# Deeper buffering of the final layernorm-and-residual stage, with part of its statistics work moved between engines

A Trainium2 kernel in raw Bass, reviewed for correctness before it was run.

## The reference

~~~python
import numpy as np
import jax
import jax.numpy as jnp
def _softmax(x, axis=-1):
    return jax.nn.softmax(x, axis=axis)
def _gelu(x):
    return jax.nn.gelu(x, approximate=True)
def _silu(x):
    return jax.nn.silu(x)
def _sigmoid(x):
    return jax.nn.sigmoid(x)
def _layernorm(x, axis=-1, eps=1e-05):
    m = jnp.mean(x, axis=axis, keepdims=True)
    v = jnp.var(x, axis=axis, keepdims=True)
    return (x - m) / jnp.sqrt(v + eps)
def _scatter_add(tgt, idx, src, axis=0):
    return tgt.at[idx].add(src)
def _segment_sum(src, seg, n):
    return jax.ops.segment_sum(src, seg, n)
kernel_name = 'mk_sandwich_d1_jaxref_r4_669de5'
def setup_inputs(seed: int=0):
    np.random.seed(seed)
    _w = jnp.asarray
    def _L0_attn_setup():
        import jax, jax.numpy as jnp
        import numpy as np
        NUM_HEADS = 16
        key = jax.random.key(seed)
        ks = jax.random.split(key, 5)
        B, N, C = (4, 512, 256)
        s = 0.02
        return {'x': jax.random.normal(ks[0], (B, N, C), jnp.float32), 'w_qkv': jax.random.normal(ks[1], (C, 3 * C), jnp.float32) * s, 'b_qkv': jnp.zeros((3 * C,), jnp.float32), 'w_proj': jax.random.normal(ks[2], (C, C), jnp.float32) * s, 'b_proj': jnp.zeros((C,), jnp.float32)}
    _L0_attn_in = _L0_attn_setup()
    def _L0_ffn_setup():
        import math
        import jax, jax.numpy as jnp
        import numpy as np
        B, S, H, BOT, RD, N, K = (4, 512, 256, 128, 48, 1024, 8)
        key = jax.random.key(seed)
        ks = jax.random.split(key, 12)
        hidden_states = jax.random.normal(ks[0], (B, S, H), jnp.float32)
        q_proj_w = jax.random.normal(ks[1], (BOT, H), jnp.float32) * (1.0 / math.sqrt(H))
        router_w = jax.random.normal(ks[2], (RD, BOT), jnp.float32) * (1.0 / math.sqrt(BOT))
        aux_keys = jax.random.normal(ks[3], (N, BOT), jnp.float32) * 0.01
        aux_values = jax.random.normal(ks[4], (N, H), jnp.float32) * 0.02
        reliability_mask = jax.random.uniform(ks[5], (N,), jnp.float32)
        unc_w1 = jax.random.normal(ks[6], (H // 4, H), jnp.float32) * (1.0 / math.sqrt(H))
        unc_b1 = jnp.zeros((H // 4,), jnp.float32)
        unc_w2 = jax.random.normal(ks[7], (1, H // 4), jnp.float32) * 0.02
        unc_b2 = jnp.zeros((1,), jnp.float32)
        gate_w1 = jnp.asarray(0.5, jnp.float32)
        gate_bias = jnp.asarray(-1.0, jnp.float32)
        return {'hidden_states': hidden_states, 'q_proj_w': q_proj_w, 'router_w': router_w, 'aux_keys': aux_keys, 'aux_values': aux_values, 'reliability_mask': reliability_mask, 'unc_w1': unc_w1, 'unc_b1': unc_b1, 'unc_w2': unc_w2, 'unc_b2': unc_b2, 'gate_w1': gate_w1, 'gate_bias': gate_bias}
    _L0_ffn_in = _L0_ffn_setup()
    _d = {'L0_attn_x': _L0_attn_in['x'], 'L0_attn_w_qkv': _L0_attn_in['w_qkv'], 'L0_attn_b_qkv': _L0_attn_in['b_qkv'], 'L0_attn_w_proj': _L0_attn_in['w_proj'], 'L0_attn_b_proj': _L0_attn_in['b_proj'], 'L0_ffn_q_proj_w': _L0_ffn_in['q_proj_w'], 'L0_ffn_router_w': _L0_ffn_in['router_w'], 'L0_ffn_aux_keys': _L0_ffn_in['aux_keys'], 'L0_ffn_aux_values': _L0_ffn_in['aux_values'], 'L0_ffn_reliability_mask': _L0_ffn_in['reliability_mask'], 'L0_ffn_unc_w1': _L0_ffn_in['unc_w1'], 'L0_ffn_unc_b1': _L0_ffn_in['unc_b1'], 'L0_ffn_unc_w2': _L0_ffn_in['unc_w2'], 'L0_ffn_unc_b2': _L0_ffn_in['unc_b2'], 'L0_ffn_gate_w1': _L0_ffn_in['gate_w1'], 'L0_ffn_gate_bias': _L0_ffn_in['gate_bias']}
    _x0 = _d['L0_attn_x']
    _d['L0_attn_x'] = jax.random.normal(jax.random.fold_in(jax.random.key(seed), 1), (1, 4096, 256), dtype=_x0.dtype)
    del _x0
    return _d
def reference(L0_attn_x, L0_attn_w_qkv, L0_attn_b_qkv, L0_attn_w_proj, L0_attn_b_proj, L0_ffn_q_proj_w, L0_ffn_router_w, L0_ffn_aux_keys, L0_ffn_aux_values, L0_ffn_reliability_mask, L0_ffn_unc_w1, L0_ffn_unc_b1, L0_ffn_unc_w2, L0_ffn_unc_b2, L0_ffn_gate_w1, L0_ffn_gate_bias):
    def _L0_attn_ref(x, w_qkv, b_qkv, w_proj, b_proj):
        import jax, jax.numpy as jnp
        import numpy as np
        NUM_HEADS = 16
        B, N, C = x.shape
        H = NUM_HEADS
        D = C // H
        scale = D ** (-0.5)
        qkv = x @ w_qkv + b_qkv
        qkv = qkv.reshape(B, N, 3, H, D)
        q, k, v = (jnp.moveaxis(qkv, 2, 0)[i] for i in range(3))
        scores = jnp.einsum('bqhd,bkhd->bhqk', q.astype(jnp.float32), k.astype(jnp.float32)) * scale
        attn = jax.nn.softmax(scores, axis=-1).astype(q.dtype)
        out = jnp.einsum('bhqk,bkhd->bqhd', attn, v).reshape(B, N, C)
        return out @ w_proj + b_proj
    def _L0_ffn_ref(hidden_states, q_proj_w, router_w, aux_keys, aux_values, reliability_mask, unc_w1, unc_b1, unc_w2, unc_b2, gate_w1, gate_bias):
        import math
        import jax, jax.numpy as jnp
        import numpy as np
        B, S, H, BOT, RD, N, K = (4, 512, 256, 128, 48, 1024, 8)
        query = jnp.einsum('bsh,dh->bsd', hidden_states, q_proj_w)
        rq = jnp.einsum('bsd,rd->bsr', query, router_w)
        rk = jnp.einsum('nd,rd->nr', aux_keys, router_w)
        scores = jnp.einsum('bsr,nr->bsn', rq, rk) / math.sqrt(RD)
        scores = scores + reliability_mask[None, None, :]
        top_scores, top_idx = jax.lax.top_k(scores, K)
        mean = hidden_states.mean(axis=-1, keepdims=True)
        variance = ((hidden_states - mean) ** 2).mean(axis=-1)
        log_var = jnp.log1p(variance)
        normalized_var = log_var / (log_var.mean() + 1e-06)
        h1 = jax.nn.gelu(jnp.einsum('bsh,fh->bsf', hidden_states, unc_w1) + unc_b1, approximate=False)
        learned = (jnp.einsum('bsf,of->bso', h1, unc_w2) + unc_b2)[..., 0]
        uncertainty = jnp.clip(normalized_var * 0.5 + jax.nn.sigmoid(learned) * 2.5, 0.0, 5.0)
        gate = jax.nn.sigmoid(gate_w1 * uncertainty + gate_bias)
        w = jax.nn.softmax(top_scores, axis=-1)
        v = aux_values[top_idx]
        agg = jnp.einsum('bsk,bskh->bsh', w, v)
        out = hidden_states + gate[..., None] * agg
        return out
    x = L0_attn_x
    x = x + _layernorm(_L0_attn_ref(_layernorm(x, axis=-1), L0_attn_w_qkv, L0_attn_b_qkv, L0_attn_w_proj, L0_attn_b_proj), axis=-1)
    x = x + _layernorm(_L0_ffn_ref(_layernorm(x, axis=-1), L0_ffn_q_proj_w, L0_ffn_router_w, L0_ffn_aux_keys, L0_ffn_aux_values, L0_ffn_reliability_mask, L0_ffn_unc_w1, L0_ffn_unc_b1, L0_ffn_unc_w2, L0_ffn_unc_b2, L0_ffn_gate_w1, L0_ffn_gate_bias), axis=-1)
    return x
_drawn_inputs = setup_inputs
def setup_inputs(seed=0):
    import zlib
    import numpy as np
    out = dict(_drawn_inputs(seed))
    spreads = {'L0_attn_b_qkv': (0.0, 0.1), 'L0_attn_b_proj': (0.0, 0.1), 'L0_ffn_unc_b1': (0.0, 0.8)}
    factors = {'L0_attn_w_qkv': 5.034,
     'L0_ffn_q_proj_w': 8.0,
     'L0_ffn_router_w': 8.0,
     'L0_ffn_aux_keys': 8.0,
     'L0_ffn_aux_values': 8.0,
     'L0_ffn_unc_w1': 8.0,
     'L0_ffn_unc_w2': 8.0}
    for name, (base, spread) in spreads.items():
        noise = np.random.default_rng([zlib.crc32(name.encode()), seed]).standard_normal(out[name].shape)
        drawn = base * np.exp(spread * noise) if base else spread * noise
        out[name] = jnp.asarray(drawn.astype(out[name].dtype))
    for name, factor in factors.items():
        out[name] = (out[name] * factor).astype(out[name].dtype)
    return out
~~~

## The kernel before

This version passed the check below.

Parts that the change does not touch are left out, as marked.

~~~python
from contextlib import ExitStack
import concourse.bass as bass
from concourse import mybir
F32 = mybir.dt.float32
BF16 = mybir.dt.bfloat16
ALU = mybir.AluOpType
ACT = mybir.ActivationFunctionType
AX = mybir.AxisListType
P = 128
CH = 512
EPS = 1e-5
NB = 3
SLOT_Q = [0, 0, 1, 0, 1, 2]
SLOT_K = [0, 1, 0, 2, 1, 0]
TAKEN = -3.0e38
def sandwich_kernel(nc, x, w_qkv, b_qkv, w_proj, b_proj, q_proj_w, router_w, aux_keys, aux_values,
                    reliability_mask, unc_w1, unc_b1, unc_w2, unc_b2, gate_w1, gate_bias, out):
    _, T, C = x.shape
    H = 16
    D = C // H
    NT = T // P
    NC = T // CH
    TPC = CH // P
    CC = C // P
    BOT = q_proj_w.shape[0]
    RD = router_w.shape[0]
    N = aux_keys.shape[0]
    NV = N // P
    F1 = unc_w1.shape[0]
    SCALE = float(D) ** -0.5
    RSQ = float(RD) ** -0.5
    ROWS = 6 * D
    MROWS = 3
    KG = NT // 4
    AHEAD = 2
    ITS = H * NC
    W3_LOADS = 14
    MASKROW = 64
# ... lines 39 to 41 left out
    parts_dram = nc.dram_tensor("qk_parts", (2, 3, C, T), BF16, kind="Internal").ap()
    with ExitStack() as ctx:
        def sb(name, shape, dt=F32):
            return ctx.enter_context(nc.sbuf_tensor(name, shape, dt))
        def sem(name):
            return ctx.enter_context(nc.semaphore(name))
        ps = ctx.enter_context(nc.psum_tensor("ps", [P, 8, CH], F32))
# ... lines 49 to 51 left out
        work = sb("work", [P, 8192])
        q_raw = sb("q_raw", [P, NB * T // 2])
        k_raw = sb("k_raw", [P, NB * T // 2])
        v_head = sb("v_head", [P, NB, NT, 32])
# ... lines 56 to 70 left out
        lead = sb("lead", [P, 1])
        q_stack = q_raw[:, :].bitcast(BF16).rearrange("p (b t) -> p b t", b=NB)
        k_stack = k_raw[:, :].bitcast(BF16).rearrange("p (b t) -> p b t", b=NB)
        v_rows = v_all[:, :].rearrange("p (t c) -> p t c", c=C)
        xn = work[:, 0:1024].rearrange("p (t c) -> p t c", t=TPC)
        wqkv = work[:, 2048:3584].rearrange("p (k n) -> p k n", k=CC)
        qk_f32 = k_raw[:, 0:4 * CH].rearrange("p (g t) -> p g t", g=4)
        qk_rest = k_raw[:, 4 * CH:8 * CH].rearrange("p (g t) -> p g t", g=4)
        qk_part = q_raw[:, 0:6 * CH].bitcast(BF16).rearrange("p (g r t) -> p g r t", g=4, r=3)
        bv = work[:, 3584:4096].rearrange("p (a c) -> p a c", a=2)
        bqk = work[:, 4096:4100]
        xnT = attn[:, 0:NC * CC * CH].rearrange("p (c k t) -> p c k t", c=NC, k=CC)
        v_src = [work[:, 1024 * b:1024 * (b + 1)].rearrange("p (k t) -> p k t", k=CC) for b in range(2)]
        probs = work[:, :].rearrange("p (r j t) -> p r j t", r=4, j=4)
        v_head_flat = v_head[:, :, :, :].rearrange("p b t d -> p (b t d)")
        stage_a = v_head_flat[:, 1024:2048].rearrange("p (t c) -> p t c", t=TPC)
        aT = v_head_flat[:, 2048:3072].rearrange("p (k t) -> p k t", k=CC)
        y = work[:, 2048:3072].rearrange("p (t c) -> p t c", t=TPC)
        stage_h = work[:, 3072:4096].rearrange("p (t c) -> p t c", t=TPC)
        hT = work[:, 4096:5120].rearrange("p (k t) -> p k t", k=CC)
        queryT = work[:, 5120:5632]
        rqT = work[:, 5632:6144]
        g1T = work[:, 6144:6656]
        o2 = [work[:, 1024 * b:1024 * (b + 1)].rearrange("p (t c) -> p t c", t=TPC) for b in range(2)]
        res = [work[:, 1024 * (b + 2):1024 * (b + 3)].rearrange("p (t c) -> p t c", t=TPC) for b in range(2)]
        picked_flat = [q_raw[:, 1024 * (b + 2):1024 * (b + 3)] for b in range(2)]
        wts_flat = [k_raw[:, 1024 * b:1024 * (b + 1)] for b in range(2)]
        picked = [v.rearrange("p (a n) -> p a n", a=2) for v in picked_flat]
        wts = [v.rearrange("p (a n) -> p a n", a=2) for v in wts_flat]
        sc_bank = [4, 6]
        values = k_raw[:, 2048:4096].rearrange("p (v c) -> p v c", v=NV)
        rkT = k_raw[:, 4096:5120]
        wproj = k_raw[:, 5120:5632].rearrange("p (k n) -> p k n", k=CC)
        bproj = k_raw[:, 5632:6144].rearrange("p (a c) -> p a c", a=2)
        keys = q_raw[:, 2048:3072].rearrange("p (v c) -> p v c", v=NV)
        keysT = q_raw[:, 3072:4096]
        qpw = q_raw[:, 4096:4352]
        qpT = q_raw[:, 4352:4608].rearrange("p (k n) -> p k n", k=CC)
        routw = q_raw[:, 4608:4736]
        routT = q_raw[:, 4736:4736 + RD]
        u1w = q_raw[:, 4800:5056]
        u1T = q_raw[:, 5056:5184].rearrange("p (k n) -> p k n", k=CC)
        ones = q_raw[:, 5184:5312]
        small = q_raw[:, 5312:5376]
        u1b, u2w, u2b, gw, gb = (small[:, i:i + 1] for i in range(5))
        lvs, lvm, lvr = (small[:, i:i + 1] for i in range(5, 8))
        nbias, wsum, wrec = (small[:, i:i + TPC] for i in range(8, 8 + 3 * TPC, TPC))
        lv, learned, gate, gtmp = (q_raw[:, i:i + NT] for i in range(5376, 5376 + 4 * NT, NT))
        top8 = q_raw[:, 5504:5536].rearrange("p (i e) -> p i e", i=TPC)
        o_mv = q_raw[:, 5536:5552].rearrange("p (b t s) -> p b t s", b=2, s=2)
        o_rstd, o_nmean, o_shift = (q_raw[:, i:i + 8].rearrange("p (b t) -> p b t", b=2) for i in range(5552, 5576, 8))
        wT = q_raw[:, 0:1024].rearrange("p (v t) -> p v t", v=NV)
        wT2 = q_raw[:, 0:1024].rearrange("p (a n) -> p a n", a=2)
        attn_h = attn[:, 4 * D:].rearrange("p (h t d) -> p h t d", h=H, t=NT)
        def agg_tile(n):
            return attn_h[:, :, bass.ds(n, 1), :].rearrange("p h a d -> p (h a) d")
        x_in = [sem(f"x_in{c}") for c in range(3)]
        wqkv_in = sem("wqkv_in")
        w_in = sem("w_in")
        primed = sem("primed")
        consts = sem("consts")
        st_own = sem("st_own")
        st_done = sem("st_done")
        rstd_own = sem("rstd_own")
        rstd_done = sem("rstd_done")
        pool_own = sem("pool_own")
        xn_ready = sem("xn_ready")
        t_ready = sem("t_ready")
        xnT_ready = sem("xnT_ready")
        qk_ready = sem("qk_ready")
        f_ready = sem("f_ready")
        split_own = sem("split_own")
# ... lines 143 to 150 left out
        s_ready = sem("s_ready")
        exp_done = sem("exp_done")
        m_ready = sem("m_ready")
        max_used = sem("max_used")
        negmax_ready = sem("negmax_ready")
        nmparts_ready = sem("nmparts_ready")
        vhead_ready = sem("vhead_ready")
        pv_done = sem("pv_done")
        o_evac = sem("o_evac")
        comb_ready = sem("comb_ready")
        rinv_done = sem("rinv_done")
# ... lines 162 to 175 left out
        aT_ready = sem("aT_ready")
        y_psum = sem("y_psum")
        y_own = sem("y_own")
        y_evac = sem("y_evac")
# ... lines 180 to 195 left out
        picked_ready = sem("picked_ready")
        e_ready = sem("e_ready")
        w_sum = sem("w_sum")
        wr_ready = sem("wr_ready")
        wT_psum = sem("wT_psum")
        wT_ready = sem("wT_ready")
        agg_psum = sem("agg_psum")
        agg_ready = sem("agg_ready")
        lv_ready = sem("lv_ready")
        lv_own = sem("lv_own")
        lvt_ready = sem("lvt_ready")
        g_own = sem("g_own")
        g_e = sem("g_e")
        g_a = sem("g_a")
        o_own = sem("o_own")
        o_var = sem("o_var")
        o_rs = sem("o_rs")
        o_pow = sem("o_pow")
        z_ready = sem("z_ready")
        res_ready = sem("res_ready")
        out_done = [sem("out_done0"), sem("out_done1")]
        CREDIT = {exp_done: 2, max_used: 2, pv_done: 4, o_evac: 1, comb_used: 1, nmparts_ready: 1, negmax_ready: 1, res_ready: 2, mrow_ready: 1, y_psum: 1,
                  f_ready: 8, split_done: 4, v_evac: 2, v_ready: 4, aT_psum: 1, hT_psum: 1, y_evac: 2, e_ready: 2, wT_ready: 1,
                  agg_ready: 2, l_ready: 1, agg_psum: 1,
                  wT_psum: 2}
        block = ctx.enter_context(nc.Block())
        @block.sync
        def _(sp):
            for c in range(NC):
                sp.dma_start(x_sb[:, TPC * c:TPC * (c + 1), :], x_t[:, TPC * c:TPC * (c + 1), :]).then_inc(x_in[min(c, 2)], 16)
            with sp.Fori(0, NC) as c:
                for g in range(4):
                    sp.wait_ge(split_done, c * 4 + (g + 1 + CREDIT[split_done]))
                    dst = parts_dram[g // 2, :, (g % 2) * P:(g % 2 + 1) * P, bass.ds(c * CH, CH)]
                    sp.dma_start(dst.rearrange("r f t -> f r t"), qk_part[:, g, :, :]).then_inc(parts_out[g], 16)
            for g in range(4):
                sp.wait_ge(parts_out[g], 16 * (NC + 1))
            def load_stack(h, b):
                for s in range(6):
                    for stack, qk, part in ((k_stack, 1, SLOT_K[s]), (q_stack, 0, SLOT_Q[s])):
                        sp.dma_start(stack[D * s:D * (s + 1), b, 0:T], parts_dram[qk, part, bass.ds(h * D, D), :]
                                     ).then_inc(stack_in[b], 16)
            for b in range(NB):
                load_stack(b, b)
            with sp.Fori(1, H // NB) as r:
                for b in range(NB):
                    sp.wait_ge(pv_done, r * (NB * NC * KG) + ((b - 2) * NC * KG + CREDIT[pv_done]))
                    load_stack(r * NB + b, b)
            sp.wait_ge(pv_done, (H - 3) * NC * KG + CREDIT[pv_done])
            load_stack(H - 1, (H - 1) % NB)
            sp.wait_ge(pv_done, (ITS - NC) * KG + CREDIT[pv_done])
            sp.wait_ge(w3_init, 2)
            for dst, src in (
# ... lines 249 to 264 left out
            with sp.Fori(0, NC // 2) as c2:
                for b in range(2):
                    sp.wait_ge(res_ready, c2 * 2 + (b + 1 + CREDIT[res_ready]))
                    sp.dma_start(out_t[:, bass.ds(c2 * (2 * TPC) + b * TPC, TPC), :], res[b]).then_inc(out_done[b], 16)
            for b in range(2):
                sp.wait_ge(out_done[b], 16 * (NC // 2 + 1))
        @block.gpsimd
        def _(pool):
# ... lines 273 to 289 left out
            pool.sem_inc(primed, 1)
            def powers(n, own, rs):
                pool.sem_inc(pool_passed, 1)
                pool.tensor_scalar(veps[:, 0:TPC], mv[:, 0:TPC, 1], EPS, None, ALU.add).then_inc(own, 1)
                pool.wait_ge(own, n)
                pool.tensor_tensor(rstd[:, 0:TPC], veps[:, 0:TPC], minus_half[:, 0:TPC], ALU.pow).then_inc(rs, 1)
            def x_powers(c):
# ... lines 297 to 325 left out
            def copy_v(h, b):
                pool.tensor_copy(v_head[:, b, :, 0:D], v_rows[:, :, bass.ds(h * D, D)]).then_inc(vhead_ready, 1)
            with pool.Fori(0, NC) as c:
                for j in range(2):
                    pool.wait_ge(v_evac, c * 2 + (j + 1 + CREDIT[v_evac]))
                    pair = v_rows[:, bass.ds(c * TPC + 2 * j, 2), :]
                    pool.tensor_tensor(pair, pair, bv, ALU.add).then_inc(v_biased, 1)
            pool.wait_ge(v_biased, 2 * NC)
            copy_v(0, 0)
            def split_max(mi):
                pool.wait_ge(negmax_ready, mi + 1 + CREDIT[negmax_ready])
                pool.wait_ge(mrow_ready, mi + CREDIT[mrow_ready])
                pool.sem_inc(pool_passed, 1)
                pool.tensor_copy(nm_parts[:, :, 0], negmax[:, :]).then_inc(pool_own, 1)
# ... lines 340 to 347 left out
                pool.sem_inc(pool_passed, 1)
                pool.tensor_copy(nm_parts[:, :, 2], nm_rest[:, 1, :]).then_inc(nmparts_ready, 1)
            with pool.Fori(0, AHEAD) as c:
                split_max(c)
            with pool.Fori(0, H // NB) as r:
                for b in range(NB):
                    pool.wait_ge(pv_done, r * (NB * NC * KG) + (b * NC * KG + CREDIT[pv_done]))
                    pool.sem_inc(pool_passed, 1)
                    copy_v(r * NB + (b + 1), (b + 1) % NB)
                    with pool.Fori(0, NC) as c:
                        split_max(r * (NB * NC) + c + (b * NC + AHEAD))
            pool.wait_ge(pv_done, (ITS - NC) * KG + CREDIT[pv_done])
            pool.memset(rkT, 0.0).then_inc(w3_init, 1)
            pool.memset(ones, 1.0).then_inc(w3_init, 1)
            with pool.Fori(ITS - NC + AHEAD, ITS) as c:
                split_max(c)
            def stage_attn(c):
                pool.wait_ge(aT_psum, c + CREDIT[aT_psum])
                pool.sem_inc(pool_passed, 1)
                for i in range(TPC):
                    last = pool.tensor_copy(stage_a[:, i, :].rearrange("p (h d) -> p h d", h=H),
                                            attn_h[:, :, bass.ds(c * TPC + i, 1), :].rearrange("p h a d -> p (h a) d"))
                last.then_inc(stage_a_ready, 1)
            def block_powers(c):
# ... lines 372 to 374 left out
            def stage_block(c):
                pool.wait_ge(h_ready, c + 1)
                pool.wait_ge(hT_psum, c + CREDIT[hT_psum])
                pool.sem_inc(pool_passed, 1)
                pool.tensor_copy(stage_h, v_rows[:, bass.ds(c * TPC, TPC), :]).then_inc(stage_h_ready, 1)
            pool.wait_ge(comb_used, ITS - NC + AHEAD + 1 + CREDIT[comb_used])
            stage_attn(0)
            stage_attn(1)
            pool.wait_ge(comb_used, ITS + 1 + CREDIT[comb_used])
            pool.memset(rqT, 0.0).then_inc(w3_init, 1)
            pool.wait_ge(w3_init, 3)
            pool.memset(rqT[MASKROW:MASKROW + 1, :], 1.0).then_inc(w3_init, 1)
            pool.wait_ge(w3_init, 4)
            block_powers(0)
            stage_block(0)
            stage_attn(2)
            with pool.Fori(1, NC - 2) as c:
                block_powers(c)
                stage_block(c)
                stage_attn(c + 2)
            for c in range(NC - 2, NC):
                block_powers(c)
                stage_block(c)
            def result_powers(c, b):
                pool.wait_ge(o_var, c + 1)
                pool.sem_inc(pool_passed, 1)
                pool.tensor_scalar(veps[:, :], o_mv[:, b, :, 1], EPS, None, ALU.add).then_inc(o_pow, 1)
                pool.tensor_scalar(o_nmean[:, b, :], o_mv[:, b, :, 0], -1.0, None, ALU.mult).then_inc(o_pow, 1)
                pool.wait_ge(o_pow, c * 3 + 2)
                pool.tensor_tensor(o_rstd[:, b, :], veps[:, :], minus_half[:, :], ALU.pow).then_inc(o_pow, 1)
                pool.wait_ge(o_pow, c * 3 + 3)
                pool.tensor_tensor(o_shift[:, b, :], o_nmean[:, b, :], o_rstd[:, b, :], ALU.mult).then_inc(o_rs, 1)
            def add_result(c, b):
                pool.wait_ge(z_ready, c + 1)
                pool.wait_ge(out_done[b], (c - b) * 8 + 16)
                pool.sem_inc(pool_passed, 1)
                pool.tensor_tensor(res[b], o2[b], x_sb[:, bass.ds(c * TPC, TPC), :], ALU.add).then_inc(res_ready, 1)
            result_powers(0, 0)
            with pool.Fori(0, NC // 2 - 1) as c2:
                for b in range(2):
                    result_powers(c2 * 2 + (b + 1), 1 - b)
                    add_result(c2 * 2 + b, b)
            result_powers(NC - 1, 1)
            add_result(NC - 2, 0)
            add_result(NC - 1, 1)
        @block.scalar
        def _(act):
            act.wait_ge(primed, 1)
            act.activation(lead[:, :], ident[:, 0:1], ACT.Copy)
            def move_xnT(c):
                act.wait_ge(t_ready, c + 1)
                act.activation(xnT[:, bass.ds(c, 1), :, :].rearrange("p a k t -> p (a k) t"), ps[:, 0:2, :],
                               ACT.Copy).then_inc(xnT_ready, 1)
            def evacuate_qk(c, g):
                act.wait_ge(qk_ready, c * 4 + (g + 1))
                act.wait_ge(split_done, c * 4 + (g + 1))
                act.wait_ge(parts_out[g], c * 16 + 16)
                act.activation(qk_f32[:, g, :], ps[:, 2 + g, :], ACT.Identity,
                               bias=bqk[:, g:g + 1]).then_inc(f_ready, 1)
                act.activation(qk_part[:, g, 0, :], ps[:, 2 + g, :], ACT.Identity,
                               bias=bqk[:, g:g + 1]).then_inc(f_ready, 1)
            move_xnT(0)
            act.wait_ge(w_in, 48)
            with act.Fori(0, NC - 1) as c:
                for g in range(4):
                    evacuate_qk(c, g)
# ... lines 441 to 444 left out
            def copy_xnT(c, b):
                act.wait_ge(v_ready, c * 2 + (CREDIT[v_ready] - 2))
                act.activation(v_src[b], xnT[:, bass.ds(c, 1), :, :].rearrange("p a k t -> p (a k) t"),
                               ACT.Copy).then_inc(vsrc_ready, 1)
            def evacuate_v(c):
                for j in range(2):
                    act.wait_ge(v_ready, c * 2 + (j + 1 + CREDIT[v_ready]))
                    act.activation(v_rows[:, bass.ds(c * TPC + 2 * j, 2), :],
                                   ps[:, 4 + j, :].rearrange("p (a c) -> p a c", a=2), ACT.Copy).then_inc(v_evac, 1)
            copy_xnT(0, 0)
            with act.Fori(0, NC // 2 - 1) as c2:
                for b in range(2):
                    copy_xnT(c2 * 2 + (b + 1), 1 - b)
                    evacuate_v(c2 * 2 + b)
            copy_xnT(NC - 1, 1)
            evacuate_v(NC - 2)
            evacuate_v(NC - 1)
            def move_max_row(b, c, n):
                act.wait_ge(mrow_ready, n + 1 + CREDIT[mrow_ready])
                act.activation(q_stack[ROWS:ROWS + MROWS, b, bass.ds(c * CH, CH)], ps[0:MROWS, 7, :],
                               ACT.Copy).then_inc(mrow_done, 1)
            def exponential(g, i, it):
                if i == 0:
                    act.wait_ge(pv_done, it * KG + (g + 1))
                act.wait_ge(s_ready, it * NT + (4 * g + i + 1))
                act.activation(probs[:, g % 4, i, :], ps[:, 4 + i % 2, :], ACT.Exp, scale=SCALE).then_inc(exp_done, 1)
            def move_aT(c):
                act.wait_ge(aT_psum, c + 1 + CREDIT[aT_psum])
                act.wait_ge(y_psum, c * 2 + CREDIT[y_psum])
                act.activation(aT, ps[:, 0:2, :], ACT.Copy).then_inc(aT_ready, 1)
            def attend(it, next_row):
# ... lines 476 to 483 left out
                if next_row:
                    exponential(0, 0, it + 1)
                    exponential(0, 1, it + 1)
                act.wait_ge(pv_done, it * KG + (KG + CREDIT[pv_done]))
                act.wait_ge(comb_ready, it + 1)
                act.activation(o_sb[:, :], ps[:, 6, :], ACT.Copy).then_inc(o_evac, 1)
            move_max_row(0, 0, 0)
            exponential(0, 0, 0)
# ... lines 492 to 498 left out
            with act.Fori(0, NC - 1) as c:
                attend(c + (H - 1) * NC, (0, c + 1))
            attend(ITS - 1, None)
            def move_wT(c, i):
                n = c * TPC + i
# ... lines 504 to 517 left out
                act.wait_ge(rq_psum, c + 1)
                act.activation(rqT[0:RD, :], ps[0:RD, 6, :], ACT.Copy).then_inc(rq_ready, 1)
                act.wait_ge(u_psum, c + 1)
                act.activation(g1T[0:F1, :], ps[0:F1, 7, :], ACT.Gelu, bias=u1b[0:F1, :]).then_inc(u_ready, 1)
                exponentials(c, 0)
                if two_ahead:
                    move_aT(c + 2)
                move_wT(c, 0)
                for i in range(1, TPC):
                    exponentials(c, i)
                    move_wT(c, i)
            move_aT(1)
            with act.Fori(0, NC - 2) as c:
                ffn_chunk(c, True)
            for c in range(NC - 2, NC):
                ffn_chunk(c, False)
            act.activation(lv, hvar[:, :], ACT.Ln, bias=1.0).then_inc(lv_ready, 1)
            act.wait_ge(g_own, 3)
            act.activation(gtmp, learned, ACT.Exp, scale=-1.0).then_inc(g_e, 1)
            act.wait_ge(g_a, 1)
            act.activation(gtmp, gate, ACT.Exp, scale=-1.0).then_inc(g_e, 1)
            with act.Fori(0, NC // 2) as c2:
                for b in range(2):
                    act.wait_ge(o_rs, c2 * 2 + (b + 1))
                    for i in range(TPC):
                        last = act.activation(o2[b][:, i, :], o2[b][:, i, :], ACT.Identity,
                                              bias=o_shift[:, b, i:i + 1], scale=o_rstd[:, b, i:i + 1])
                    last.then_inc(z_ready, 1)
        @block.vector
        def _(dve):
            def tile_stats(src, n, own, mv_tiles=mv):
                dve.sem_inc(dve_passed, 1)
                for i in range(TPC):
                    last = dve.bn_stats(stats[:, i, :], src(i))
                last.then_inc(own, 1)
                dve.wait_ge(own, n + 1)
                dve.sem_inc(dve_passed, 1)
                for i in range(TPC):
                    last = dve.bn_aggr(mv_tiles[:, i, :], stats[:, i, :])
                return last
            def x_tile(c, i):
                return x_sb[:, bass.ds(c * TPC + i, 1), :].rearrange("p a c -> p (a c)")
            def x_stats(c):
                tile_stats(lambda i: x_tile(c, i), c, st_own).then_inc(st_done, 1)
            def norm_chunk(c):
                dve.wait_ge(rstd_done, c + 1)
                for i in range(TPC):
                    dve.tensor_scalar(xn[:, i, :], x_tile(c, i), mv[:, i, 0:1], rstd[:, i:i + 1],
                                      ALU.subtract, ALU.mult).then_inc(xn_ready, 1)
            def split(c, g):
                f, rest, part = qk_f32[:, g, :], qk_rest[:, g, :], qk_part[:, g, :, :]
# ... lines 569 to 593 left out
            def combine_used(it):
# ... lines 595 to 598 left out
                dve.tensor_tensor(attn[:, bass.ds(it * (TPC * D), TPC * D)].rearrange("p (i d) -> p i d", i=TPC),
                                  o[:, :, 0:D], rinv[:, :].unsqueeze(2).to_broadcast([P, TPC, D]),
                                  ALU.mult).then_inc(comb_used, 1)
            def row_max(mi, it):
                dve.wait_ge(negmax_ready, mi + CREDIT[negmax_ready])
                for k in range(16):
                    dve.wait_ge(m_ready, mi * 16 + (k + 1))
                    dve.tensor_reduce(partial[:, k // 4, k % 4:k % 4 + 1], ps[:, 2 * (k % 2):2 * (k % 2) + 2, :], AX.XY,
                                      ALU.max).then_inc(max_used, 1)
                    if k == 3 and it is not None:
                        combine_used(it)
                dve.wait_ge(max_used, mi * 16 + (16 + CREDIT[max_used]))
                dve.wait_ge(nmparts_ready, mi + CREDIT[nmparts_ready])
                dve.tensor_reduce(negmax[:, :], partial[:, :, :], AX.X, ALU.max, negate=True).then_inc(negmax_ready, 1)
            with dve.Fori(0, AHEAD) as c:
                row_max(c, None)
# ... lines 615 to 626 left out
            dve.tensor_scalar(rkT[MASKROW:MASKROW + 1, :], rkT[MASKROW:MASKROW + 1, :], float(RD) ** 0.5, None,
                              ALU.mult).then_inc(w3_e, 1)
            combine_used(ITS - 1)
            dve.wait_ge(w3_t, 2)
# ... lines 631 to 634 left out
            def project_out(c):
                for j in range(2):
                    dve.wait_ge(y_psum, c * 2 + (j + 1 + CREDIT[y_psum]))
                    dve.tensor_tensor(y[:, 2 * j:2 * j + 2, :], ps[:, 2 + j, :].rearrange("p (a c) -> p a c", a=2),
                                      bproj, ALU.add).then_inc(y_evac, 1)
                dve.wait_ge(y_evac, c * 2 + (2 + CREDIT[y_evac]))
                tile_stats(lambda i: y[:, i, :], c * 7, y_own).then_inc(var_ready, 1)
            def add_block(c):
                dve.wait_ge(rs_ready, c * 2 + 1)
# ... lines 644 to 648 left out
                xc = x_sb[:, bass.ds(c * TPC, TPC), :]
                dve.tensor_tensor(xc, xc, y, ALU.add).then_inc(y_own, 1)
            def block_stats(c):
                dve.wait_ge(y_own, c * 7 + 3)
                tile_stats(lambda i: x_tile(c, i), c * 7 + 3, y_own).then_inc(var_ready, 1)
            def norm_block(c):
                dve.wait_ge(rs_ready, c * 2 + 2)
# ... lines 656 to 659 left out
            def norm_stats(c):
                dve.wait_ge(h_ready, c + 1)
                tile_stats(lambda i: h_tile(c, i), c * 7 + 4, y_own).then_inc(y_own, 1)
                dve.wait_ge(y_own, c * 7 + 6)
                dve.tensor_copy(hvar[:, bass.ds(c * TPC, TPC)], mv[:, 0:TPC, 1]).then_inc(y_own, 1)
                dve.wait_ge(y_own, c * 7 + 7)
            def take_top(c, i):
# ... lines 667 to 683 left out
            def keep_agg(c, i):
# ... lines 685 to 687 left out
                dve.tensor_scalar(agg_tile(n), ps[:, 2 + i % 2, 0:C].rearrange("p (h d) -> p h d", h=H),
                                  wrec[:, i:i + 1], None, ALU.mult).then_inc(agg_ready, 1)
            def ffn_chunk(c, ahead):
                if ahead:
# ... lines 692 to 694 left out
                dve.wait_ge(l_psum, c + 1)
                dve.tensor_copy(learned[:, bass.ds(c * TPC, TPC)], ps[:, 3, 0:TPC]).then_inc(l_ready, 1)
                take_top(c, 1)
                if ahead:
# ... lines 699 to 726 left out
            dve.reduce_sum(lvs, lv, axis=AX.X).then_inc(lv_own, 1)
            dve.tensor_scalar(learned, learned, u2b, None, ALU.add).then_inc(g_own, 1)
            dve.wait_ge(lvt_ready, 1)
            dve.tensor_scalar(lvm, ps[:, 2, 0:1], 1.0 / T, 1e-6, ALU.mult, ALU.add).then_inc(g_own, 1)
            dve.wait_ge(g_own, 2)
            dve.reciprocal(lvr, lvm).then_inc(g_own, 1)
            dve.wait_ge(g_own, 3)
            dve.tensor_scalar(lv, lv, lvr, 0.5, ALU.mult, ALU.mult).then_inc(g_own, 1)
            dve.wait_ge(g_e, 1)
            dve.tensor_scalar(gtmp, gtmp, 1.0, None, ALU.add).then_inc(g_own, 1)
            dve.wait_ge(g_own, 5)
            dve.reciprocal(gate, gtmp).then_inc(g_own, 1)
            dve.wait_ge(g_own, 6)
            dve.scalar_tensor_tensor(out=lv, in0=gate, scalar=2.5, in1=lv, op0=ALU.mult, op1=ALU.add).then_inc(g_own, 1)
            dve.wait_ge(g_own, 7)
            dve.tensor_scalar(lv, lv, 0.0, 5.0, ALU.max, ALU.min).then_inc(g_own, 1)
            dve.wait_ge(g_own, 8)
            dve.tensor_scalar(gate, lv, gw, gb, ALU.mult, ALU.add).then_inc(g_a, 1)
            dve.wait_ge(g_e, 2)
            dve.tensor_scalar(gtmp, gtmp, 1.0, None, ALU.add).then_inc(g_own, 1)
            dve.wait_ge(g_own, 9)
            dve.reciprocal(gate, gtmp).then_inc(g_own, 1)
            dve.wait_ge(g_own, 10)
            with dve.Fori(0, NC // 2) as c2:
                for b in range(2):
                    c = c2 * 2 + b
                    own = c2 * 4 + 2 * b
                    dve.wait_ge(res_ready, c2 * 2 + (b - 1 + CREDIT[res_ready]))
                    for i in range(TPC):
                        n = c * TPC + i
                        last = dve.scalar_tensor_tensor(
                            out=o2[b][:, i, :].rearrange("p (h d) -> p h d", h=H), in0=agg_tile(n),
                            scalar=gate[:, bass.ds(n, 1)], in1=h_tile(c, i).rearrange("p (h d) -> p h d", h=H),
                            op0=ALU.mult, op1=ALU.add)
                    last.then_inc(o_own, 1)
                    dve.wait_ge(o_own, own + 1)
                    tile_stats(lambda i: o2[b][:, i, :], own + 1, o_own, o_mv[:, b, :, :]).then_inc(o_var, 1)
        @block.tensor
        def _(pe):
            def transpose_chunk(src, done):
                for i in range(TPC):
                    for k in range(CC):
                        last = pe.transpose(ps[:, k, P * i:P * (i + 1)], src[:, i, P * k:P * (k + 1)], ident[:, :])
                last.then_inc(done, 1)
            def project_qk(c, g):
                if g == 0:
                    pe.wait_ge(xnT_ready, c + 1)
                pe.wait_ge(f_ready, c * 8 + 2 * (g + 1))
                for k in range(CC):
                    last = pe.matmul(ps[:, 2 + g, :], wqkv[:, k, P * g:P * (g + 1)], xnT_block(c, k),
                                     start=(k == 0), stop=(k == CC - 1))
                last.then_inc(qk_ready, 1)
            def xnT_block(c, k):
                return xnT[:, bass.ds(c, 1), k, :].rearrange("p a t -> p (a t)")
            def project_v(c, b, j):
                pe.wait_ge(vsrc_ready, c + 1)
                pe.wait_ge(v_evac, c * 2 + (j + 1))
                for a in range(2):
# ... lines 785 to 800 left out
            for g in range(4):
                project_qk(NC - 1, g)
            with pe.Fori(0, NC // 4) as c2:
                for b in range(2):
                    for j in range(2):
                        project_v(c2 * 2 + b, b, j)
            def max_pair(k, mi, b1, c):
                pe.wait_ge(max_used, mi * 16 + (k + 1))
                for e in range(2):
                    last = pe.matmul(ps[:, 2 * (k % 2) + e, :], q_stack[0:ROWS, b1, bass.ds(c * CH + (k // 4) * P, P)],
# ... lines 811 to 813 left out
            def score(g, i, it, b, c):
                pe.wait_ge(exp_done, it * NT + (4 * g + i + 1))
                pe.matmul(ps[:, 4 + i % 2, :], k_stack[0:ROWS + MROWS, b, P * (4 * g + i):P * (4 * g + i + 1)],
                          q_stack[0:ROWS + MROWS, b, bass.ds(c * CH, CH)], start=True, stop=True).then_inc(s_ready, 1)
            def weighted_values(g, it, b):
                pe.wait_ge(exp_done, it * NT + (4 * g + 4 + CREDIT[exp_done]))
                if g == 0:
                    pe.wait_ge(o_evac, it + 1)
                for j in range(4):
                    last = pe.matmul(ps[32 * j:32 * j + 32, 6, :], v_head[:, b, 4 * g + j, :], probs[:, g % 4, j, :],
                                     start=(g == 0), stop=(g == KG - 1))
                last.then_inc(pv_done, 1)
            def combine(it):
                pe.wait_ge(o_evac, it + 1)
                pe.wait_ge(comb_used, it + 1)
                for i in range(TPC):
                    last = pe.matmul(ps[:, 7, 32 * i:32 * i + D + 1], o_sb[:, P * i:P * (i + 1)], sel[:, :],
                                     start=True, stop=True)
                last.then_inc(comb_ready, 1)
            def max_row(n):
                pe.wait_ge(nmparts_ready, n + 1 + CREDIT[nmparts_ready])
                pe.wait_ge(comb_used, n + CREDIT[comb_used])
                for i in range(TPC):
                    last = pe.matmul(ps[0:MROWS, 7, P * i:P * (i + 1)], nm_parts[:, i, :], ident_bf[:, :],
                                     start=True, stop=True)
                last.then_inc(mrow_ready, 1)
            def first_scores(it, b, c):
                pe.wait_ge(mrow_done, it + 1)
# ... lines 842 to 883 left out
            def transpose_weights():
                pe.wait_ge(w3_in, 16 * W3_LOADS)
                pe.wait_ge(max_used, ITS * 16 + CREDIT[max_used])
                for v in range(NV):
                    pe.transpose(ps[:, v // 4, P * (v % 4):P * (v % 4 + 1)], keys[:, v, :], ident[:, :])
# ... lines 889 to 901 left out
            def project_out(c, j):
                pe.wait_ge(aT_ready, c + 1)
                pe.wait_ge(y_evac, c * 2 + (j + 1))
                for a in range(2):
                    i = 2 * j + a
                    for k in range(CC):
                        last = pe.matmul(ps[:, 2 + j, C * a:C * (a + 1)], aT[:, k, P * i:P * (i + 1)], wproj[:, k, :],
                                         start=(k == 0), stop=(k == CC - 1))
                last.then_inc(y_psum, 1)
            def first_transpose():
                pe.wait_ge(w3_e, 6)
# ... lines 913 to 988 left out
INPUTS = ["L0_attn_x", "L0_attn_w_qkv", "L0_attn_b_qkv", "L0_attn_w_proj", "L0_attn_b_proj", "L0_ffn_q_proj_w",
          "L0_ffn_router_w", "L0_ffn_aux_keys", "L0_ffn_aux_values", "L0_ffn_reliability_mask", "L0_ffn_unc_w1",
          "L0_ffn_unc_b1", "L0_ffn_unc_w2", "L0_ffn_unc_b2", "L0_ffn_gate_w1", "L0_ffn_gate_bias"]
def kernel(**inputs):
# ... lines 993 to 997 left out
    for name in INPUTS:
        a = np.ascontiguousarray(inputs[name])
        arrays[name] = a
        args.append(nc.dram_tensor(name, a.shape, mybir.dt.from_np(a.dtype), kind="ExternalInput").ap())
    shape = arrays["L0_attn_x"].shape
    args.append(nc.dram_tensor("out", shape, F32, kind="ExternalOutput").ap())
# ... lines 1004 to 1007 left out
~~~

## The change

The last stage adds the gated aggregate to the normalised block input, applies a layernorm, adds the residual and stores the result. The change gives this stage four `o2` buffers instead of two, so the Vector engine can run up to four chunks ahead of the Pool engine's residual add, while `res` stays double-buffered. The negated mean `o_nmean` is now computed on the Vector engine beside the statistics, which takes one instruction per chunk off the Pool engine. The loops of the Vector, Scalar and Pool engines are unrolled by four, and the credits and counts are adjusted to match.

~~~diff
--- before.py
+++ after.py
@@ -90,10 +90,10 @@
         hT = work[:, 4096:5120].rearrange("p (k t) -> p k t", k=CC)
         queryT = work[:, 5120:5632]
         rqT = work[:, 5632:6144]
         g1T = work[:, 6144:6656]
-        o2 = [work[:, 1024 * b:1024 * (b + 1)].rearrange("p (t c) -> p t c", t=TPC) for b in range(2)]
-        res = [work[:, 1024 * (b + 2):1024 * (b + 3)].rearrange("p (t c) -> p t c", t=TPC) for b in range(2)]
+        o2 = [work[:, 1024 * b:1024 * (b + 1)].rearrange("p (t c) -> p t c", t=TPC) for b in range(4)]
+        res = [work[:, 1024 * (b + 4):1024 * (b + 5)].rearrange("p (t c) -> p t c", t=TPC) for b in range(2)]
         picked_flat = [q_raw[:, 1024 * (b + 2):1024 * (b + 3)] for b in range(2)]
         wts_flat = [k_raw[:, 1024 * b:1024 * (b + 1)] for b in range(2)]
         picked = [v.rearrange("p (a n) -> p a n", a=2) for v in picked_flat]
         wts = [v.rearrange("p (a n) -> p a n", a=2) for v in wts_flat]
@@ -116,10 +116,10 @@
         lvs, lvm, lvr = (small[:, i:i + 1] for i in range(5, 8))
         nbias, wsum, wrec = (small[:, i:i + TPC] for i in range(8, 8 + 3 * TPC, TPC))
         lv, learned, gate, gtmp = (q_raw[:, i:i + NT] for i in range(5376, 5376 + 4 * NT, NT))
         top8 = q_raw[:, 5504:5536].rearrange("p (i e) -> p i e", i=TPC)
-        o_mv = q_raw[:, 5536:5552].rearrange("p (b t s) -> p b t s", b=2, s=2)
-        o_rstd, o_nmean, o_shift = (q_raw[:, i:i + 8].rearrange("p (b t) -> p b t", b=2) for i in range(5552, 5576, 8))
+        o_mv = q_raw[:, 5536:5568].rearrange("p (b t s) -> p b t s", b=4, s=2)
+        o_rstd, o_nmean, o_shift = (q_raw[:, i:i + 16].rearrange("p (b t) -> p b t", b=4) for i in range(5568, 5616, 16))
         wT = q_raw[:, 0:1024].rearrange("p (v t) -> p v t", v=NV)
         wT2 = q_raw[:, 0:1024].rearrange("p (a n) -> p a n", a=2)
         attn_h = attn[:, 4 * D:].rearrange("p (h t d) -> p h t d", h=H, t=NT)
         def agg_tile(n):
@@ -213,9 +213,9 @@
         o_pow = sem("o_pow")
         z_ready = sem("z_ready")
         res_ready = sem("res_ready")
         out_done = [sem("out_done0"), sem("out_done1")]
-        CREDIT = {exp_done: 2, max_used: 2, pv_done: 4, o_evac: 1, comb_used: 1, nmparts_ready: 1, negmax_ready: 1, res_ready: 2, mrow_ready: 1, y_psum: 1,
+        CREDIT = {exp_done: 2, max_used: 2, pv_done: 4, o_evac: 1, comb_used: 1, nmparts_ready: 1, negmax_ready: 1, res_ready: 4, mrow_ready: 1, y_psum: 1,
                   f_ready: 8, split_done: 4, v_evac: 2, v_ready: 4, aT_psum: 1, hT_psum: 1, y_evac: 2, e_ready: 2, wT_ready: 1,
                   agg_ready: 2, l_ready: 1, agg_psum: 1,
                   wT_psum: 2}
         block = ctx.enter_context(nc.Block())
@@ -398,26 +398,27 @@
             def result_powers(c, b):
                 pool.wait_ge(o_var, c + 1)
                 pool.sem_inc(pool_passed, 1)
                 pool.tensor_scalar(veps[:, :], o_mv[:, b, :, 1], EPS, None, ALU.add).then_inc(o_pow, 1)
-                pool.tensor_scalar(o_nmean[:, b, :], o_mv[:, b, :, 0], -1.0, None, ALU.mult).then_inc(o_pow, 1)
-                pool.wait_ge(o_pow, c * 3 + 2)
+                pool.wait_ge(o_pow, c * 2 + 1)
                 pool.tensor_tensor(o_rstd[:, b, :], veps[:, :], minus_half[:, :], ALU.pow).then_inc(o_pow, 1)
-                pool.wait_ge(o_pow, c * 3 + 3)
+                pool.wait_ge(o_pow, c * 2 + 2)
                 pool.tensor_tensor(o_shift[:, b, :], o_nmean[:, b, :], o_rstd[:, b, :], ALU.mult).then_inc(o_rs, 1)
-            def add_result(c, b):
+            def add_result(c, b, out_count):
                 pool.wait_ge(z_ready, c + 1)
-                pool.wait_ge(out_done[b], (c - b) * 8 + 16)
+                pool.wait_ge(out_done[b % 2], out_count)
                 pool.sem_inc(pool_passed, 1)
-                pool.tensor_tensor(res[b], o2[b], x_sb[:, bass.ds(c * TPC, TPC), :], ALU.add).then_inc(res_ready, 1)
+                pool.tensor_tensor(res[b % 2], o2[b], x_sb[:, bass.ds(c * TPC, TPC), :], ALU.add).then_inc(res_ready, 1)
             result_powers(0, 0)
-            with pool.Fori(0, NC // 2 - 1) as c2:
-                for b in range(2):
-                    result_powers(c2 * 2 + (b + 1), 1 - b)
-                    add_result(c2 * 2 + b, b)
-            result_powers(NC - 1, 1)
-            add_result(NC - 2, 0)
-            add_result(NC - 1, 1)
+            with pool.Fori(0, NC // 4 - 1) as c4:
+                for b in range(4):
+                    result_powers(c4 * 4 + (b + 1), (b + 1) % 4)
+                    add_result(c4 * 4 + b, b, c4 * 32 + 16 * (b // 2 + 1))
+            for b in range(4):
+                c = NC - 4 + b
+                if b < 3:
+                    result_powers(c + 1, b + 1)
+                add_result(c, b, 16 * (c // 2 + 1))
         @block.scalar
         def _(act):
             act.wait_ge(primed, 1)
             act.activation(lead[:, :], ident[:, 0:1], ACT.Copy)
@@ -535,11 +536,11 @@
             act.wait_ge(g_own, 3)
             act.activation(gtmp, learned, ACT.Exp, scale=-1.0).then_inc(g_e, 1)
             act.wait_ge(g_a, 1)
             act.activation(gtmp, gate, ACT.Exp, scale=-1.0).then_inc(g_e, 1)
-            with act.Fori(0, NC // 2) as c2:
-                for b in range(2):
-                    act.wait_ge(o_rs, c2 * 2 + (b + 1))
+            with act.Fori(0, NC // 4) as c4:
+                for b in range(4):
+                    act.wait_ge(o_rs, c4 * 4 + (b + 1))
                     for i in range(TPC):
                         last = act.activation(o2[b][:, i, :], o2[b][:, i, :], ACT.Identity,
                                               bias=o_shift[:, b, i:i + 1], scale=o_rstd[:, b, i:i + 1])
                     last.then_inc(z_ready, 1)
@@ -746,22 +747,24 @@
             dve.tensor_scalar(gtmp, gtmp, 1.0, None, ALU.add).then_inc(g_own, 1)
             dve.wait_ge(g_own, 9)
             dve.reciprocal(gate, gtmp).then_inc(g_own, 1)
             dve.wait_ge(g_own, 10)
-            with dve.Fori(0, NC // 2) as c2:
-                for b in range(2):
-                    c = c2 * 2 + b
-                    own = c2 * 4 + 2 * b
-                    dve.wait_ge(res_ready, c2 * 2 + (b - 1 + CREDIT[res_ready]))
+            with dve.Fori(0, NC // 4) as c4:
+                for b in range(4):
+                    c = c4 * 4 + b
+                    own = c4 * 12 + 3 * b
+                    dve.wait_ge(res_ready, c4 * 4 + (b - 3 + CREDIT[res_ready]))
                     for i in range(TPC):
                         n = c * TPC + i
                         last = dve.scalar_tensor_tensor(
                             out=o2[b][:, i, :].rearrange("p (h d) -> p h d", h=H), in0=agg_tile(n),
                             scalar=gate[:, bass.ds(n, 1)], in1=h_tile(c, i).rearrange("p (h d) -> p h d", h=H),
                             op0=ALU.mult, op1=ALU.add)
                     last.then_inc(o_own, 1)
                     dve.wait_ge(o_own, own + 1)
-                    tile_stats(lambda i: o2[b][:, i, :], own + 1, o_own, o_mv[:, b, :, :]).then_inc(o_var, 1)
+                    tile_stats(lambda i: o2[b][:, i, :], own + 1, o_own, o_mv[:, b, :, :]).then_inc(o_own, 1)
+                    dve.wait_ge(o_own, own + 3)
+                    dve.tensor_scalar(o_nmean[:, b, :], o_mv[:, b, :, 0], -1.0, None, ALU.mult).then_inc(o_var, 1)
         @block.tensor
         def _(pe):
             def transpose_chunk(src, done):
                 for i in range(TPC):
~~~

## The check

The check is the build for the chip, then a run in the instruction-level simulator with its race detector on. The run must end, and the outputs must be finite and agree with the reference within bounds. The ways it can end:

A. it passes
B. a data race: two accesses to the same memory (SBUF, PSUM or DRAM) that nothing orders, a PSUM bank conflict among them
C. a semaphore race: a wait that different increments can meet, or an increment or clear that is not ordered with a wait and can change what the wait sees
D. deadlock or hang: instructions wait on each other for ever, whether the build finds the cycle, the simulator stops, or the run times out
E. NaN or inf turns up in an output or on the way
F. wrong values: finite, but they differ from the reference by more than the check allows
G. a read of memory that was never written or still holds another tile's data, or an access out of bounds
H. the build refuses the kernel: no space, an operand or instruction that the hardware rules do not allow, or a check of the builder such as low-precision accumulation
I. the chip stops the program with an error

## The review, before the run

Sizes: NC = 8 chunks, TPC = 4, NT = 32. The 4-unrolled loops run 2 trips on Vector and Scalar. Pool runs 1 trip and then a Python epilogue for chunks 4 to 7.

**New aliases in `work` (most at risk).** `o2[2]` is 2048:3072, which is `y`. `o2[3]` is 3072:4096, which is `stage_h`. `res[0]` is 4096:5120, which is `hT`. `res[1]` is 5120:6144, which is `queryT` plus `rqT`.
- `y` is written and read only by the Vector engine. Its last read, the residual add, increments `y_own`, and `block_stats` waits on `c * 7 + 3`.
- `stage_h` is last read by the chunk-7 transposes on the PE. The scores and aggregates of that chunk come later on the PE, and the Vector engine consumes them before the gate and before any `o2` write.
- `hT` and `queryT` are read by PE matmuls whose results Scalar awaits through `rq_psum` and `u_psum`. `rqT` is read by the scores that `take_top` consumes. Pool first writes `res` after `z_ready`, which follows all of these.
- `g1T` starts at 6144 and is not touched.

**New columns in `q_raw`.** `o_mv` is 5536:5568, `o_rstd` 5568:5584, `o_nmean` 5584:5600 and `o_shift` 5600:5616. `q_raw` has 6144 columns and `top8` ends at 5536, so nothing overlaps. The old `q_stack` data there is slot 2, last used by head 14; head 15 uses slot 0. The reshapes hold: 32 = 4·4·2 and 16 = 4·4.

**`o_own`.** There are three increments per chunk: last `scalar_tensor_tensor`, last `bn_stats`, last `bn_aggr`. `own = c4 * 12 + 3 * b` equals 3c. The waits are 3c+1, 3c+2 (inside `tile_stats`, n = own+1) and 3c+3 before the `o_nmean` write. The last wait also orders reuse of `stats`.

**`o_var`.** It is now raised once per chunk by the `o_nmean` instruction, after the wait on `own + 3`. Pool's `o_var >= c + 1` therefore covers both the variance in `o_mv` and `o_nmean`.

**`o_pow`.** Two increments per chunk remain, awaited at `c * 2 + 1` and `c * 2 + 2`. The second wait also shows the `pow` has finished reading `veps` before the next chunk rewrites it.

**`res_ready`.** The credit is 4. Vector waits for c − 3 + 4 = c + 1, so chunks 0 to 3 start on credit and chunk 4 needs 5, which is `add_result(0)`. That is the last reader of `o2[0]`. SP uses `b + 1 + CREDIT[res_ready]`, so it waits for c + 5, which is `add_result(c)`.

**`out_done`.** The unchanged closing wait of `16 * (NC // 2 + 1)` implies a primed 16. Chunk c needs 16·(c//2 + 1). The loop gives `c4 * 32 + 16 * (b // 2 + 1)`, the same number, and the epilogue writes it directly. `res[b % 2]` matches SP's `res[b]`, because 4·c4 + b has the parity of b.

**Small-buffer reuse after four chunks.** Vector rewrites `o_mv[:, b]` and `o_nmean[:, b]` only after `add_result(c − 4)`. That waited on `z_ready`, which waited on `o_rs`, raised by the last reader of `o_nmean`. Pool rewrites `o_rstd` and `o_shift` after that same `z_ready`.

**Deadlock.** Pool runs `result_powers(c + 1)` before `add_result(c)`. Vector's chunk c + 1 needs only `add_result(c − 3)`, already done. Powers cover 0, then 1 to 4 in the loop, then 5 to 7. Adds cover 0 to 3, then 4 to 7. Scalar waits for `o_rs` at c + 1.

**Shapes and numerics.** The arithmetic is the same fp32 work. `n` reaches 31. Negation by `tensor_scalar` is legal on Vector, and no PSUM access changed.

**Least trust.** The aliasing of `res` over `hT`, `queryT` and `rqT` deserves the least trust, since parts of the FFN code that order it are left out. The one-trip `pool.Fori(0, NC // 4 - 1)` is second. Neither yields a concrete fault.

Chances: A 0.90, B 0.04, C 0.01, D 0.015, E 0.003, F 0.012, G 0.005, H 0.013, I 0.002.

Forecast: A

## The result

The version passed the check.

## Which parts matter

Each of these was run through the same check:

- the change without its part at lines 402 to 419 (from `pool.tensor_scalar(o_nmean[:, b, :], o_mv[:, b, :, 0], -1.0, None, ALU`) of the kernel before: read memory that it had not written, or went out of bounds ("RuntimeError: Attempt to read data for sbuf tensor q_raw (id: 10) accessed memory that's partially uninitialized")
- the change without its part at lines 750 to 763 (from `with dve.Fori(0, NC // 2) as c2:`) of the kernel before: read memory that it had not written, or went out of bounds ("RuntimeError: Attempt to read data for sbuf tensor q_raw (id: 10) accessed memory that's partially uninitialized")

## Why

The tail handles NC = 8 chunks: T is 4096 and CH is 512. Its two main parts must agree, and both reverted runs show that.

**`o_nmean` needs its writer on Vector.** The new Pool code only reads it: `pool.tensor_tensor(o_shift[:, b, :], o_nmean[:, b, :], o_rstd[:, b, :], ALU.mult)`. Vector writes it after `dve.wait_ge(o_own, own + 3)` and raises `o_var` with that same instruction, so Pool's wait for `c + 1` covers both `o_mv` and `o_nmean`. With the Vector part reverted, nothing writes `o_nmean`. That run stopped on a partially uninitialised read of `q_raw`. By the code, the first such read is Pool's `o_shift` product for chunk 0.

**Scalar's four groups need Pool's four groups.** Scalar reads `o_shift[:, b, i:i + 1]` and `o_rstd[:, b, i:i + 1]` for b from 0 to 3. With the Pool part reverted, Pool fills only groups 0 and 1. Chunk 2 raises `o_rs` after group 0 is written, and Scalar then reads group 2. That run also stopped on uninitialised `q_raw`. The message names no instruction, so both pairings are inferred.

"Partially" fits the layout. Columns 5536 to 5616 lie in `q_stack` slot 2. In the lines shown that slot receives 96 stacked rows plus three maximum rows, which leaves partitions 99 to 127 unwritten.

**`o_own` and `o_pow`.** Vector makes three `o_own` increments a chunk, matching `own = c4 * 12 + 3 * b` and waits for `own + 1`, `own + 2` and `own + 3`. Without the last wait, `o_nmean` could read `o_mv` before `bn_aggr` has landed (not run). Pool makes two `o_pow` increments, matching `c * 2 + 1` and `c * 2 + 2`. Keeping the old `c * 3 + 2` would hang chunk 0: Pool would wait for 2, only the `veps` instruction before it would have counted, and the next increment comes after the wait (not run).

**`o2` reuse.** Vector waits for `c4 * 4 + (b - 3 + CREDIT[res_ready])`, which is c + 1. If `res_ready` is primed with its credit of 4, chunk 4 needs the first `add_result`, the last reader of `o2[0]`. The credit cancels between priming and wait, so the depth comes from `b - 3`. With `b - 4`, chunk 4 could overwrite `o2[0]` while it is still in use (not run).

**`res` reuse.** Chunk c waits for 16·(c // 2 + 1): 16, 16, 32, 32 in the single Pool loop trip, then 48, 48, 64, 64 in the epilogue. With `out_done` primed at 16, each value after the first pair means one more store from that `res` buffer has landed. The old `(c - b) * 8 + 16`, with b now reaching 3, would give 16 for chunk 2 and let Pool overwrite `res[0]` during its store (not run).

**New aliases in `work`.** `o2[2]` and `o2[3]` cover `y` and `stage_h`. The `res` buffers cover `hT`, `queryT` and `rqT`. Vector reaches the tail only after the gate's waits, and Pool writes `res` only after `z_ready`. The passing run under the race detector supports this order.

**What is not settled.** No run isolates the aliases, the credit, the `o_own` wait or the `out_done` counts. The priming lines and parts of the FFN chain are left out above.

## On a chip

The pass shows ordering and values in the simulator and leaves open timing and the chip's own numerics, such as Pool's `pow`, for which nothing is shown. The SBUF page of the Trainium skill says a Vector instruction with two SBUF inputs and a GpSimd instruction that reads SBUF contend: whichever starts first blocks the other until it finishes. `scalar_tensor_tensor` on Vector and `add_result` on Pool are such a pair, so the gain from deeper buffering is not established by this run.

## The review in hindsight

The forecast was right. Two steps decided it. The first was "Pool's `o_var >= c + 1` therefore covers both the variance in `o_mv` and `o_nmean`", which closes the hand-over of `o_nmean` to Vector. The second was the count for `res_ready`, which shows that chunk 4 needs `add_result(0)` before it overwrites `o2[0]`. The run with the Vector part reverted fits the first step: without Vector's write, Pool's read of `o_nmean` has no writer. It does not test the `o_var` wait itself.

One gap is real but harmless here. The review checked the new `q_raw` columns for overlap and for reuse, and it set out the Pool and Scalar coverage by chunk. It noted that old `q_stack` slot 2 data lies there, but not which partitions that data fills, and it did not pair each group b = 0 to 3 with its first writer and first reader. Both reverted runs failed by reading uninitialised `q_raw`. They are not the version that was forecast, so they do not make the 0.005 for G wrong. The code shows what the pairing rests on: Scalar indexes four groups, so Pool must write four, and slot 2 of `q_stack` is visibly filled on only 99 of 128 partitions.

Naming the `res` aliases as the least trusted place was fair, since parts of that chain are left out. No run above tests that place alone.

## What to carry to other kernels

When an instruction moves to another engine, check that the old reader's wait is now met by an increment that shows the new writer done. When a buffer grows from two groups to four, pair the first writer and first reader of every group on every engine. Here, reverting either the Pool part or the Vector part alone ended in a read of uninitialised memory. As the Vector engine page of the Trainium skill states, the drain between Vector instructions does not make it safe for one to read what the previous one wrote, and a semaphore removes the stale read. So check that a count shows the producer of a moved instruction's input done and that the moved instruction waits for it, or, on one engine, that an explicit drain stands between them.
